# A change to a kernel

A Trainium2 kernel in raw Bass. Each change is traced through the code before it is run; then its result is given, and at the end why.

## The kernel

This version passes the check below.

~~~python
import concourse.bass as bass
from concourse import mybir
from contextlib import ExitStack
def flamingo_gated_block(nc: bass.Bass, x, ctx, g_xattn, g_ffn, conv_kernel, conv_skip,
                         router_w, gate_w, up_w, down_w, out):
    fp32 = mybir.dt.float32
    bf16 = mybir.dt.bfloat16
    f16 = mybir.dt.float16
    i32 = mybir.dt.int32
    ALU = mybir.AluOpType
    ACT = mybir.ActivationFunctionType
    AX = mybir.AxisListType
    P = 128
    B, C, L = x.shape
    H = conv_kernel.shape[0]
    D = C // H
    LB = L // P
    PAIRS = D * D
    NP = PAIRS * B
    E, _, F = gate_w.shape
    KD = L // P
    KF = F // P
    N = B * C
    FULL = N // P
    NBLK = FULL + E - 1
    TURNS = (NBLK - 1) // 2
    SURE = (FULL - 2) // 2
    assert FULL % 2 == 0 and NBLK == 2 * TURNS + 1
    EPS = 1e-5
    TR = 4
    MEAN, RSTD, COEF = L, L + 1, L + 2
    ROW = L + 3
    SKIP = 4 * N
    stack = ExitStack()
    with stack:
        def sb(name, shape, dt=fp32):
            return stack.enter_context(nc.sbuf_tensor(name, shape, dt))
        def sem(name):
            return stack.enter_context(nc.semaphore(name))
        wg = sb("wg", [P, E, KD, F])
        wu = sb("wu", [P, E, KD, F])
        wd = sb("wd", [P, E, KF, L])
        wr = sb("wr", [P, KD, E])
        xcs = sb("xcs", [P, max(2 * B * L, NBLK * ROW)])
        xs = xcs[:, 0:B * L].rearrange("p (b l) -> p b l", b=B)
        cs = xcs[:, B * L:2 * B * L].rearrange("p (b l) -> p b l", b=B)
        xb = xcs[:, 0:NBLK * ROW].rearrange("p (s r) -> p s r", r=ROW)
        kT = sb("kT", [P, H, LB, D, B])
        qT = sb("qT", [P, H, LB, D, B])
        x2T = kT[:, :, :, :, :].rearrange("p h a d b -> p (h a d b)").rearrange("p (b k c) -> p b k c", b=B, k=KD)
        toep = sb("toep", [P, H, L])
        ring = sb("ring", [P, (TR + 2) * LB * NP])
        kv = ring[:, 0:TR * LB * NP].rearrange("p (t a i j b) -> p t a i j b", t=TR, a=LB, i=D, j=D)
        prod = ring[:, TR * LB * NP:].rearrange("p (t a i j b) -> p t a i j b", t=2, a=LB, i=D, j=D)
        att = sb("att", [P, LB, H, D, B])
        qn = att[:, :, :, :, :].rearrange("p a h j b -> p (a h j b)").rearrange("p (b l) -> p b l", b=B)
        xrow = sb("xrow", [P, B, ROW])
        kpad = sb("kpad", [H, P + L])
        conv_k = sb("conv_k", [H, L])
        skip = sb("skip", [H, 1])
        ident = sb("ident", [P, P])
        tri = sb("tri", [P, P], bf16)
        ones = sb("ones", [P, P], bf16)
        ones_f = sb("ones_f", [P, P])
        wrc = sb("wrc", [P, KD, E])
        gates = sb("gates", [P, 2])
        tanhs = sb("tanhs", [P, 2])
        stats = sb("stats", [P, 2, B, 6])
        mv = sb("mv", [P, 2, B, 2])
        std = sb("std", [P, 2, B])
        rstd = sb("rstd", [P, 2, B])
        k_thr = sb("k_thr", [P, FULL])
        e_score = sb("e_score", [P, E])
        s_num = sb("s_num", [P, NBLK + 1])
        row_num = sb("row_num", [P, P])
        token = sb("token", [P, B])
        turn_num = sb("turn_num", [P, 2, TURNS])
        tri_e = sb("tri_e", [P, E, E])
        z = sb("z", [P, B, E])
        enz = sb("enz", [P, B, E])
        low = sb("low", [P, B])
        top = sb("top", [P, B])
        cand = sb("cand", [P, B, E])
        topc = sb("topc", [P, B])
        oh = sb("oh", [P, B, E], bf16)
        cmpb = sb("cmpb", [P, E, FULL])
        nblk = sb("nblk", [P, E])
        startm = sb("startm", [P, E, E])
        startb = sb("startb", [P, E])
        place = sb("place", [P, B, E])
        rank = sb("rank", [P, B])
        over = sb("over", [P, B, FULL])
        blks = sb("blks", [P, B])
        row_in = sb("row_in", [P, B])
        blk_of = sb("blk_of", [P, B])
        at_row = sb("at_row", [P, B, P], f16)
        at_blk = sb("at_blk", [P, B, 2, NBLK], f16)
        miss = sb("miss", [P, NBLK])
        fetch = sb("fetch", [P, NBLK], i32)
        store = sb("store", [P, NBLK], i32)
        cmpp = sb("cmpp", [P, 2, TURNS])
        n_blk = sb("n_blk", [P, 1])
        n_more = sb("n_more", [P, 2], i32)
        cmps = sb("cmps", [P, NBLK, E])
        blk_expert = sb("blk_expert", [P, NBLK], i32)
        cut = [0]
        def ff(n):
            cut[0] += 2 * n
            return ring[:, cut[0] - 2 * n:cut[0]].rearrange("p (t n) -> p t n", t=2)
        xn, xT, sg, hid, hT, yo = ff(L), ff(L), ff(F), ff(F), ff(F), ff(L)
        banks = stack.enter_context(nc.psum_tensor("banks", [P, 8, 512], fp32))
        bank = [banks[:, i, :] for i in range(8)]
        kpad_dram = nc.dram_tensor("kpad_dram", [H, P + L], fp32).ap()
        rows_dram = nc.dram_tensor("rows_dram", [N, ROW], fp32).ap()
        ctx_in = [sem(f"ctx_in{i}") for i in range(2)]; x_in = [sem(f"x_in{i}") for i in range(2)]; conv_in = sem("conv_in"); gates_in = sem("gates_in")
        wr_in = sem("wr_in"); wts_in = sem("wts_in")
        kpad_zero = sem("kpad_zero"); kpad_full = sem("kpad_full"); kpad_out = sem("kpad_out")
        toep_in = [sem(f"toep_in{i}") for i in range(H // TR)]
        ident_made = sem("ident_made"); ident_zero = sem("ident_zero"); consts_made = sem("consts_made")
        consts_step = sem("consts_step")
        colsum_done = sem("colsum_done"); wrc_made = sem("wrc_made")
        tanh_made = sem("tanh_made")
        ln_step = sem("ln_step"); std_made = sem("std_made"); q_made = sem("q_made")
        k_turned = sem("k_turned"); kT_made = sem("kT_made")
        q_turned = sem("q_turned"); qT_made = sem("qT_made")
        kv_made = [sem(f"kv_made{i}") for i in range(TR)]
        conv_done = [sem(f"conv_done{i}") for i in range(TR)]
        conv_read = [sem(f"conv_read{i}") for i in range(2)]
        prod_made = sem("prod_made")
        att_made = sem("att_made")
        att_turned = sem("att_turned"); x2_made = sem("x2_made"); x2_turned = sem("x2_turned"); x2T_made = sem("x2T_made"); logits_done = sem("logits_done")
        z_made = sem("z_made"); enz_made = sem("enz_made"); route_step = sem("route_step"); top_made = sem("top_made"); onehot_made = sem("onehot_made")
        counts_done = sem("counts_done"); ranks_done = sem("ranks_done"); spots_made = sem("spots_made"); slots_done = sem("slots_done")
        slots_made = sem("slots_made"); experts_made = sem("experts_made")
        rows_made = sem("rows_made"); rows_out = sem("rows_out")
        xb_in = [sem(f"xb_in{i}") for i in range(2)]
        xn_made = sem("xn_made"); xn_turned = sem("xn_turned"); xT_made = sem("xT_made")
        gate_done = sem("gate_done"); up_done = sem("up_done"); silu_made = sem("silu_made")
        hid_made = sem("hid_made"); hid_turned = sem("hid_turned"); hT_made = sem("hT_made")
        down_done = sem("down_done"); y_made = sem("y_made")
        y_out = [sem(f"y_out{i}") for i in range(2)]
        def backwards(ap):
            *outer, (step, n) = ap.ap
            return bass.AP(ap.tensor, ap.offset + step * (n - 1), [*outer, (-step, n)])
        def in_time_blocks(ap, turned=False):
            ap = ap.rearrange("p (a l) -> p a l", a=LB)
            return backwards(ap) if turned else ap
        half = B // 2
        CONSTS = 8
        block = stack.enter_context(nc.Block())
        def steps(eng, one, finish):
            one(1, 1)
            one(2, 0)
            with eng.Fori(1, SURE) as t:
                one(t * 2 + 1, 1)
                one(t * 2 + 2, 0)
            evens = eng.value_load(n_more[0:1, 0:1], min_val=SURE, max_val=TURNS)
            odds = eng.value_load(n_more[0:1, 1:2], min_val=SURE, max_val=TURNS - 1)
            with eng.Fori(SURE, TURNS - 1) as t:
                with eng.If(evens > t):
                    one(t * 2 + 1, 1)
                with eng.If(odds > t):
                    one(t * 2 + 2, 0)
            with eng.If(evens > TURNS - 1):
                one(2 * TURNS - 1, 1)
            with eng.If(evens > odds):
                finish(odds * 2 + 2, 0)
            with eng.If(odds > evens - 1):
                finish(odds * 2 + 1, 1)
        @block.sync
        def _(sp):
            sp.dma_start(conv_k[:, :], conv_kernel).then_inc(conv_in, 16)
            sp.dma_start(skip[:, :], conv_skip.rearrange("(h o) -> h o", o=1)).then_inc(conv_in, 16)
            for i in range(2):
                sp.dma_start(xs[:, i * half:(i + 1) * half], x.rearrange("b c l -> c b l")[:, i * half:(i + 1) * half]
                             ).then_inc(x_in[i], 16)
            for i in range(2):
                sp.dma_start(cs[:, i * half:(i + 1) * half],
                             ctx.rearrange("b c l -> c b l")[:, i * half:(i + 1) * half]).then_inc(ctx_in[i], 16)
            sp.wait_ge(kpad_full, 2)
            sp.wait_ge(kpad_zero, 1)
            sp.dma_start(kpad_dram, kpad[:, :]).then_inc(kpad_out, 16)
            sp.wait_ge(kpad_out, 16)
            for t in range(H // TR):
                sp.dma_start(toep[:, t * TR:(t + 1) * TR, :],
                             bass.AP(kpad_dram.tensor, t * TR * (P + L), [[1, P], [P + L, TR], [1, L]])
                             ).then_inc(toep_in[t], 16)
            with sp.Fori(0, E) as e:
                def of(w):
                    return w[:, bass.ds(e, 1)].rearrange("p o k n -> p (o k) n")
                def row(w, k):
                    return w[bass.ds(e, 1)].rearrange("o (p k) n -> p (o k) n", k=k)
                sp.dma_start(of(wg), row(gate_w, KD)).then_inc(wts_in, 16)
                sp.dma_start(of(wu), row(up_w, KD)).then_inc(wts_in, 16)
                sp.dma_start(of(wd), row(down_w, KF)).then_inc(wts_in, 16)
            sp.wait_ge(rows_made, 1)
            sp.dma_start(rows_dram.rearrange("(b c) r -> c b r", b=B), xrow[:, :, :]).then_inc(rows_out, 16)
        @block.gpsimd
        def _(pool):
            nc.gpsimd.memset(kpad[:, L:L + P], 0.0).then_inc(kpad_zero, 1)
            nc.gpsimd.memset(ident[:, :], 0.0).then_inc(ident_zero, 1)
            pool.wait_ge(ident_zero, 1)
            nc.gpsimd.affine_select(out=ident[:, :], in_=ident[:, :], compare_op=ALU.not_equal, fill=1.0, base=0,
                                    pattern=[[-1, P]], channel_multiplier=1).then_inc(ident_made, 1)
            nc.gpsimd.memset(ones_f[:, :], 1.0).then_inc(consts_step, 1)
            nc.gpsimd.memset(tri[:, :], 1.0).then_inc(consts_step, 1)
            nc.gpsimd.memset(ones[:, :], 1.0).then_inc(consts_step, 1)
            nc.gpsimd.memset(tri_e[:, :, :], 1.0).then_inc(consts_step, 1)
            pool.wait_ge(consts_step, 4)
            nc.gpsimd.affine_select(out=tri[:, :], in_=tri[:, :], compare_op=ALU.is_gt, fill=0.0, base=0,
                                    pattern=[[1, P]], channel_multiplier=-1).then_inc(consts_made, 1)
            nc.gpsimd.affine_select(out=tri_e[:, :, :], in_=tri_e[:, :, :], compare_op=ALU.is_gt, fill=0.0, base=0,
                                    pattern=[[1, E], [-1, E]], channel_multiplier=0).then_inc(consts_made, 1)
            def count(dst, pattern, base=0, per_partition=0):
                nc.gpsimd.iota(dst, pattern=pattern, base=base, channel_multiplier=per_partition,
                               allow_small_or_imprecise_dtypes=True).then_inc(consts_made, 1)
            count(k_thr[:, :], [[P, FULL]])
            count(e_score[:, :], [[-1, E]], base=E)
            count(s_num[:, :], [[1, NBLK + 1]])
            count(row_num[:, :], [[1, P]])
            count(token[:, :], [[C, B]], per_partition=1)
            count(turn_num[:, :, :], [[1, 2], [2, TURNS]], base=2)
            pool.wait_ge(kT_made, 4)
            with pool.Fori(0, H // TR) as t:
                for u in range(TR):
                    h = t * TR + u
                    pool.wait_ge(conv_done[u], t + 1)
                    for a in range(LB):
                        k = kT[:, bass.ds(h, 1), a, :, :].rearrange("p o d b -> p (o d) b")
                        nc.gpsimd.tensor_tensor(kv[:, u, a], k.unsqueeze(2).to_broadcast([P, D, D, B]),
                                                k.unsqueeze(1).to_broadcast([P, D, D, B]),
                                                ALU.mult).then_inc(kv_made[u], 1)
            def gather(s):
                if s >= 2:
                    pool.wait_ge(xb_in[s % 2], 16 * (s // 2))
                pool.indirect_dma_start(out=xb[:, s, :], out_offset=None, in_=rows_dram,
                                        in_offset=bass.IndirectOffsetOnAxis(ap=fetch[:, s:s + 1], axis=0)
                                        ).then_inc(xb_in[s % 2], 16)
            last_token = nc.gpsimd.to_reg(N - 1)
            def send(s):
                pool.wait_ge(y_made, s + 1)
                pool.indirect_dma_start(out=out, out_offset=bass.IndirectOffsetOnAxis(ap=store[:, s:s + 1], axis=0),
                                        in_=yo[:, s % 2, :], in_offset=None, bounds_check=last_token,
                                        oob_is_err=False).then_inc(y_out[s % 2], 16)
            pool.wait_ge(slots_made, 1)
            pool.wait_ge(rows_out, 16)
            for s in range(4):
                gather(s)
            pool.wait_ge(slots_made, 3)
            pool.wait_ge(experts_made, 1)
            more = [pool.value_load(n_more[0:1, 0:1], min_val=SURE, max_val=TURNS),
                    pool.value_load(n_more[0:1, 1:2], min_val=SURE, max_val=TURNS - 1)]
            def if_there(one, s):
                if s < FULL:
                    one(s)
                elif s < NBLK:
                    with pool.If(more[s % 2] > s // 2 - 1):
                        one(s)
            for s in range(NBLK):
                if_there(gather, s + 4)
                if_there(send, s)
            pool.wait_ge(y_out[0], more[0] * 16 + 16)
            pool.wait_ge(y_out[1], more[1] * 16 + 16)
        @block.scalar
        def _(act):
            act.dma_start(wr[:, :, :], router_w.rearrange("(p k) e -> p k e", k=KD)).then_inc(wr_in, 16)
            act.dma_start(gates[:, 0:1], g_xattn.partition_broadcast(P)).then_inc(gates_in, 16)
            act.dma_start(gates[:, 1:2], g_ffn.partition_broadcast(P)).then_inc(gates_in, 16)
            act.wait_ge(ln_step, 1)
            nc.scalar.activation(std[:, 0, :], std[:, 0, :], ACT.Sqrt).then_inc(std_made, 1)
            for src, dst, turned, made in ((0, kT, k_turned, kT_made), (4, qT, q_turned, qT_made)):
                for i, n in enumerate((0, 2, 1, 3)):
                    a, b0 = n // 2, (n % 2) * half
                    act.wait_ge(turned, i + 1)
                    nc.scalar.activation(dst[:, :, a, :, b0:b0 + half].rearrange("p h d b -> p b h d"),
                                         bank[src + n][:, :].rearrange("p (b h d) -> p b h d", b=half, d=D),
                                         ACT.Copy).then_inc(made, 1)
            act.wait_ge(gates_in, 32)
            nc.scalar.activation(tanhs[:, :], gates[:, :], ACT.Tanh).then_inc(tanh_made, 1)
            for n in range(4):
                act.wait_ge(x2_turned, n + 1)
                nc.scalar.activation(x2T[:, 2 * n:2 * n + 2].rearrange("p b k c -> p (b k c)"), bank[n][:, :],
                                     ACT.Copy).then_inc(x2T_made, 1)
            act.wait_ge(ln_step, 2)
            nc.scalar.activation(std[:, 1, :], std[:, 1, :], ACT.Sqrt).then_inc(std_made, 1)
            act.wait_ge(z_made, 1)
            nc.scalar.activation(enz[:, :, :], z[:, :, :], ACT.Exp, scale=-1.0).then_inc(enz_made, 1)
            def copy_xT(s, par):
                act.wait_ge(xn_turned, s + 1)
                nc.scalar.activation(xT[:, par, :], bank[4][:, par * L:par * L + L], ACT.Copy).then_inc(xT_made, 1)
            def silu(s, par):
                act.wait_ge(gate_done, s + 1)
                nc.scalar.activation(sg[:, par, :], bank[par][:, :], ACT.Silu).then_inc(silu_made, 1)
            def copy_hT(s, par):
                act.wait_ge(hid_turned, s + 1)
                nc.scalar.activation(hT[:, par, :], bank[5 + par][:, :], ACT.Copy).then_inc(hT_made, 1)
            def one(s, par):
                copy_hT(s - 1, 1 - par)
                silu(s, par)
                copy_xT(s + 1, 1 - par)
            def finish(s, par):
                copy_hT(s - 1, 1 - par)
                silu(s, par)
                copy_hT(s, par)
            copy_xT(0, 0)
            silu(0, 0)
            copy_xT(1, 1)
            act.wait_ge(experts_made, 1)
            steps(act, one, finish)
        @block.vector
        def _(dve):
            for par in range(2):
                dve.sem_inc(conv_read[par], 1)
            dve.wait_ge(conv_in, 32)
            nc.vector.tensor_copy(kpad[:, 0:L - 1], backwards(conv_k[:, 1:L])).then_inc(kpad_full, 1)
            nc.vector.tensor_tensor(kpad[:, L - 1:L], conv_k[:, 0:1], skip[:, :], ALU.add).then_inc(kpad_full, 1)
            own = [0]
            def link(ins):
                own[0] += 1
                ins.then_inc(route_step, 1)
                dve.wait_ge(route_step, own[0])
            def statistics(n):
                for b in range(B):
                    ins = nc.vector.bn_aggr(mv[:, n, b, :], stats[:, n, b, :])
                link(ins)
                nc.vector.tensor_scalar(std[:, n, :], mv[:, n, :, 1], EPS, None, ALU.add).then_inc(ln_step, 1)
                dve.wait_ge(std_made, n + 1)
                link(nc.vector.reciprocal(rstd[:, n, :], std[:, n, :]))
            for b in range(B):
                if b % half == 0:
                    dve.wait_ge(x_in[b // half], 16)
                ins = nc.vector.bn_stats(stats[:, 0, b, :], xs[:, b, :])
            link(ins)
            statistics(0)
            for b in range(B):
                nc.vector.tensor_scalar(in_time_blocks(qn[:, b, :], True), in_time_blocks(xs[:, b, :]),
                                        mv[:, 0, b, 0:1], rstd[:, 0, b:b + 1],
                                        ALU.subtract, ALU.mult).then_inc(q_made, 1)
            dve.wait_ge(colsum_done, 1)
            for k in range(KD):
                nc.vector.scalar_tensor_tensor(out=wrc[:, k, :], in0=bank[3][:, 0:E], scalar=-1.0 / L,
                                               in1=wr[:, k, :], op0=ALU.mult, op1=ALU.add).then_inc(wrc_made, 1)
            dve.wait_ge(qT_made, 4)
            with dve.Fori(0, H // TR) as t:
                for u in range(TR):
                    h = t * TR + u
                    par = u % 2
                    dve.wait_ge(conv_done[u], t + 2)
                    q = qT[:, bass.ds(h, 1), :, :, :].rearrange("p o a d b -> p (o a d) b")
                    y = banks[:, 2 * par:2 * par + 2, :].rearrange("p a (i j b) -> p (a i) j b", i=D, j=D)
                    nc.vector.tensor_tensor(prod[:, par].rearrange("p a i j b -> p (a i) j b"), y,
                                            q.unsqueeze(2).to_broadcast([P, LB * D, D, B]),
                                            ALU.mult).then_inc(conv_read[par], 1)
                    dve.wait_ge(conv_read[par], t * (TR // 2) + u // 2 + 2)
                    o = att[:, :, bass.ds(h, 1), :, :].rearrange("p a o j b -> p (a o) (j b)")
                    nc.vector.tensor_reduce(o, prod[:, par].rearrange("p a i j b -> p a (j b) i"), AX.X,
                                            ALU.add).then_inc(att_made, 1)
            dve.wait_ge(tanh_made, 1)
            for n in range(4):
                dve.wait_ge(att_turned, n + 1)
                nc.vector.scalar_tensor_tensor(
                    out=xrow[:, 2 * n:2 * n + 2, 0:L].rearrange("p b (a l) -> p b a l", a=LB),
                    in0=backwards(bank[4 + n % 3][:, :].rearrange("p (b a l) -> p b a l", b=2, a=LB)),
                    scalar=tanhs[:, 0:1], in1=xs[:, 2 * n:2 * n + 2, :].rearrange("p b (a l) -> p b a l", a=LB),
                    op0=ALU.mult, op1=ALU.add).then_inc(x2_made, 1)
            dve.wait_ge(x2_made, 4)
            for b in range(B):
                ins = nc.vector.bn_stats(stats[:, 1, b, :], xrow[:, b, 0:L])
            link(ins)
            statistics(1)
            nc.vector.tensor_copy(xrow[:, :, MEAN], mv[:, 1, :, 0])
            nc.vector.tensor_copy(xrow[:, :, RSTD], rstd[:, 1, :])
            def over_e(ap):
                return ap.unsqueeze(2).to_broadcast([P, B, E])
            def per_b(ap):
                return ap.unsqueeze(1).to_broadcast([P, B, E])
            dve.wait_ge(logits_done, 4)
            nc.vector.tensor_tensor(z[:, :, :], bank[7][:, 0:B * E].rearrange("p (b e) -> p b e", b=B),
                                    over_e(rstd[:, 1, :]), ALU.mult).then_inc(z_made, 1)
            dve.wait_ge(enz_made, 1)
            dve.wait_ge(consts_made, CONSTS)
            link(nc.vector.tensor_scalar(enz[:, :, :], enz[:, :, :], 1.0, None, ALU.add))
            link(nc.vector.tensor_reduce(low[:, :], enz[:, :, :], AX.X, ALU.min))
            link(nc.vector.tensor_tensor(cand[:, :, :], enz[:, :, :], over_e(low[:, :]), ALU.is_equal))
            nc.vector.reciprocal(top[:, :], low[:, :]).then_inc(top_made, 1)
            link(nc.vector.tensor_tensor(cand[:, :, :], cand[:, :, :], per_b(e_score[:, :]), ALU.mult))
            link(nc.vector.tensor_reduce(topc[:, :], cand[:, :, :], AX.X, ALU.max))
            nc.vector.tensor_tensor(oh[:, :, :], cand[:, :, :], over_e(topc[:, :]),
                                    ALU.is_equal).then_inc(onehot_made, 1)
            dve.wait_ge(top_made, 1)
            nc.vector.tensor_scalar(xrow[:, :, COEF], top[:, :], tanhs[:, 1:2], None, ALU.mult).then_inc(rows_made, 1)
            dve.wait_ge(ranks_done, 1)
            link(nc.vector.tensor_tensor(place[:, :, :], bank[5][:, 0:B * E].rearrange("p (b e) -> p b e", b=B),
                                         oh[:, :, :], ALU.mult))
            link(nc.vector.tensor_reduce(rank[:, :], place[:, :, :], AX.X, ALU.add))
            link(nc.vector.tensor_tensor(over[:, :, :], rank[:, :].unsqueeze(2).to_broadcast([P, B, FULL]),
                                         k_thr[:, :].unsqueeze(1).to_broadcast([P, B, FULL]), ALU.is_ge))
            link(nc.vector.tensor_reduce(blks[:, :], over[:, :, 1:FULL], AX.X, ALU.add))
            link(nc.vector.scalar_tensor_tensor(out=row_in[:, :], in0=blks[:, :], scalar=-float(P), in1=rank[:, :],
                                                op0=ALU.mult, op1=ALU.add))
            nc.vector.tensor_tensor(at_row[:, :, :], row_in[:, :].unsqueeze(2).to_broadcast([P, B, P]),
                                    row_num[:, :].unsqueeze(1).to_broadcast([P, B, P]),
                                    ALU.is_equal).then_inc(spots_made, 1)
            link(nc.vector.tensor_tensor(cmpb[:, :, :], bank[6][:, 0:E].unsqueeze(2).to_broadcast([P, E, FULL]),
                                         k_thr[:, :].unsqueeze(1).to_broadcast([P, E, FULL]), ALU.is_gt))
            link(nc.vector.tensor_reduce(nblk[:, :], cmpb[:, :, :], AX.X, ALU.add))
            link(nc.vector.tensor_tensor(startm[:, :, :], nblk[:, :].unsqueeze(1).to_broadcast([P, E, E]),
                                         tri_e[:, :, :], ALU.mult))
            link(nc.vector.tensor_reduce(startb[:, :], startm[:, :, :], AX.X, ALU.add))
            link(nc.vector.tensor_tensor(place[:, :, :], per_b(startb[:, :]), oh[:, :, :], ALU.mult))
            link(nc.vector.tensor_reduce(blk_of[:, :], place[:, :, :], AX.X, ALU.add))
            link(nc.vector.tensor_tensor(blk_of[:, :], blk_of[:, :], blks[:, :], ALU.add))
            link(nc.vector.tensor_tensor(at_blk[:, :, 1, :], blk_of[:, :].unsqueeze(2).to_broadcast([P, B, NBLK]),
                                         s_num[:, 0:NBLK].unsqueeze(1).to_broadcast([P, B, NBLK]), ALU.is_equal))
            nc.vector.tensor_tensor(at_blk[:, :, 0, :], at_blk[:, :, 1, :],
                                    token[:, :].unsqueeze(2).to_broadcast([P, B, NBLK]),
                                    ALU.mult).then_inc(spots_made, 1)
            link(nc.vector.tensor_tensor(n_blk[:, :], startb[:, E - 1:E], nblk[:, E - 1:E], ALU.add))
            link(nc.vector.tensor_tensor(cmpp[:, :, :], n_blk[:, :].unsqueeze(2).to_broadcast([P, 2, TURNS]),
                                         turn_num[:, :, :], ALU.is_gt))
            link(nc.vector.tensor_tensor(cmps[:, :, 1:E], startb[:, 1:E].unsqueeze(1).to_broadcast([P, NBLK, E - 1]),
                                         s_num[:, 0:NBLK].unsqueeze(2).to_broadcast([P, NBLK, E - 1]), ALU.is_le))
            with nc.allow_low_precision(reason="whole numbers below 2 ** 24"):
                nc.vector.tensor_reduce(n_more[:, :], cmpp[:, :, :], AX.X, ALU.add)
                nc.vector.tensor_reduce(blk_expert[:, :], cmps[:, :, 1:E], AX.X, ALU.add).then_inc(experts_made, 1)
            dve.wait_ge(slots_done, 1)
            nc.vector.tensor_copy(fetch[:, :], bank[7][:, 0:NBLK]).then_inc(slots_made, 1)
            nc.vector.tensor_scalar(miss[:, :], bank[7][:, NBLK:2 * NBLK], -float(SKIP), float(SKIP),
                                    ALU.mult, ALU.add).then_inc(slots_made, 1)
            dve.wait_ge(slots_made, 2)
            nc.vector.tensor_tensor(store[:, :], miss[:, :], bank[7][:, 0:NBLK], ALU.add).then_inc(slots_made, 1)
            def xb_at(s):
                return xb[:, s, :] if isinstance(s, int) else xb[:, bass.ds(s, 1), :].rearrange("p o r -> p (o r)")
            def normalise(s, par, arrived):
                dve.wait_ge(xb_in[par], arrived)
                nc.vector.tensor_scalar(xn[:, par, :], xb_at(s)[:, 0:L], xb_at(s)[:, MEAN:MEAN + 1],
                                        xb_at(s)[:, RSTD:RSTD + 1], ALU.subtract, ALU.mult).then_inc(xn_made, 1)
            def gated(s, par):
                dve.wait_ge(silu_made, s + 1)
                dve.wait_ge(up_done, s + 1)
                nc.vector.tensor_tensor(hid[:, par, :], sg[:, par, :], bank[2 + par][:, :],
                                        ALU.mult).then_inc(hid_made, 1)
            def combine(s, par, sent):
                dve.wait_ge(down_done, s + 1)
                if sent is not None:
                    dve.wait_ge(y_out[par], sent)
                nc.vector.scalar_tensor_tensor(out=yo[:, par, :], in0=bank[7][:, par * L:par * L + L],
                                               scalar=xb_at(s)[:, COEF:COEF + 1], in1=xb_at(s)[:, 0:L],
                                               op0=ALU.mult, op1=ALU.add).then_inc(y_made, 1)
            def one(s, par):
                normalise(s + 1, 1 - par, (s + par) * 8 + 16)
                gated(s, par)
                combine(s - 1, 1 - par, None if isinstance(s, int) and s < 3 else (s - 1 - (1 - par)) * 8)
            def finish(s, par):
                gated(s, par)
                combine(s - 1, 1 - par, (s - 1 - (1 - par)) * 8)
                combine(s, par, (s - par) * 8)
            normalise(0, 0, 16)
            normalise(1, 1, 16)
            gated(0, 0)
            dve.wait_ge(experts_made, 1)
            steps(dve, one, finish)
        @block.tensor
        def _(pe):
            for u in range(TR):
                pe.sem_inc(conv_done[u], 1)
            pe.wait_ge(ident_made, 1)
            for n in (0, 2, 1, 3):
                a, b0 = n // 2, (n % 2) * half
                pe.wait_ge(ctx_in[n % 2], 16)
                for b in range(half):
                    mm = nc.tensor.transpose(bank[n][:, b * C:b * C + C], cs[:, b0 + b, a * P:a * P + P], ident[:, :])
                mm.then_inc(k_turned, 1)
            for n in (0, 2, 1, 3):
                a, b0 = n // 2, (n % 2) * half
                pe.wait_ge(q_made, b0 + half)
                for b in range(half):
                    mm = nc.tensor.transpose(bank[4 + n][:, b * C:b * C + C], qn[:, b0 + b, a * P:a * P + P],
                                             ident[:, :])
                mm.then_inc(q_turned, 1)
            pe.wait_ge(kT_made, 4)
            pe.wait_ge(wr_in, 16)
            pe.wait_ge(consts_step, 4)
            for k in range(KD):
                mm = nc.tensor.matmul(bank[3][:, 0:E], ones_f[:, :], wr[:, k, :], start=(k == 0), stop=(k == KD - 1))
            mm.then_inc(colsum_done, 1)
            for h in range(H):
                t, u, par = h // TR, h % TR, h % 2
                pe.wait_ge(toep_in[t], 16)
                pe.wait_ge(kv_made[u], (t + 1) * LB)
                pe.wait_ge(conv_read[par], h // 2 + 1)
                if h == 1:
                    pe.wait_ge(wrc_made, KD)
                cols = [kv[:, u, a].rearrange("p i j b -> p (i j b)") for a in range(LB)]
                nc.tensor.matmul(bank[2 * par][:, :], toep[:, h, P:L], cols[0], start=True, stop=True)
                nc.tensor.matmul(bank[2 * par + 1][:, :], toep[:, h, 0:P], cols[0], start=True, stop=False)
                nc.tensor.matmul(bank[2 * par + 1][:, :], toep[:, h, P:L], cols[1], start=False,
                                 stop=True).then_inc(conv_done[u], 1)
            pe.wait_ge(att_made, H)
            for n in range(4):
                if n == 3:
                    pe.wait_ge(x2_made, 1)
                for b in range(2):
                    for a in range(LB):
                        mm = nc.tensor.transpose(bank[4 + n % 3][:, (b * LB + a) * P:(b * LB + a) * P + P],
                                                 att[:, a, :, :, 2 * n + b].rearrange("p h j -> p (h j)"),
                                                 ident[:, :])
                mm.then_inc(att_turned, 1)
            def turn_x2(n):
                pe.wait_ge(x2_made, n + 1)
                for b in range(2):
                    for k in range(KD):
                        mm = nc.tensor.transpose(bank[n][:, (b * KD + k) * P:(b * KD + k) * P + P],
                                                 xrow[:, 2 * n + b, k:L:KD], ident[:, :])
                mm.then_inc(x2_turned, 1)
            def logits(n):
                pe.wait_ge(x2T_made, n + 1)
                for b in (2 * n, 2 * n + 1):
                    for k in range(KD):
                        mm = nc.tensor.matmul(bank[7][:, b * E:b * E + E], x2T[:, b, k, :], wrc[:, k, :],
                                              start=(k == 0), stop=(k == KD - 1))
                mm.then_inc(logits_done, 1)
            turn_x2(0)
            for n in range(1, 4):
                turn_x2(n)
                logits(n - 1)
            logits(3)
            pe.wait_ge(onehot_made, 1)
            pe.wait_ge(consts_made, CONSTS)
            nc.tensor.matmul(bank[5][:, 0:B * E], tri[:, :], oh[:, :, :].rearrange("p b e -> p (b e)"),
                             start=True, stop=False)
            for k in range(1, B):
                nc.tensor.matmul(bank[5][:, k * E:B * E], ones[:, :],
                                 oh[:, 0:B - k, :].rearrange("p b e -> p (b e)"), start=False, stop=(k == B - 1))
            for b in range(B):
                mm = nc.tensor.matmul(bank[6][:, 0:E], ones[:, :], oh[:, b, :], start=(b == 0), stop=(b == B - 1))
            mm.then_inc(ranks_done, 1)
            pe.wait_ge(spots_made, 2)
            for b in range(B):
                mm = nc.tensor.matmul(bank[7][:, 0:2 * NBLK], at_row[:, b, :],
                                      at_blk[:, b, :, :].rearrange("p a s -> p (a s)"),
                                      start=(b == 0), stop=(b == B - 1))
            mm.then_inc(slots_done, 1)
            def turn_x(s, par):
                pe.wait_ge(xn_made, s + 1)
                for k in range(KD):
                    mm = nc.tensor.transpose(bank[4][:, par * L + k * P:par * L + k * P + P], xn[:, par, k::KD],
                                             ident[:, :])
                mm.then_inc(xn_turned, 1)
            def expert(s):
                at = blk_expert[0:1, s:s + 1] if isinstance(s, int) else blk_expert[0:1, bass.ds(s, 1)]
                return nc.tensor.value_load(at, min_val=0, max_val=E - 1)
            def gate_up(s, par):
                e = expert(s)
                pe.wait_ge(xT_made, s + 1)
                for w, base, done in ((wg, 0, gate_done), (wu, 2, up_done)):
                    for k in range(KD):
                        mm = nc.tensor.matmul(bank[base + par][:, :], xT[:, par, k * P:k * P + P],
                                              w[:, bass.ds(e, 1), k, :].rearrange("p o f -> p (o f)"),
                                              start=(k == 0), stop=(k == KD - 1))
                    mm.then_inc(done, 1)
            def turn_h(s, par):
                pe.wait_ge(hid_made, s + 1)
                for k in range(KF):
                    mm = nc.tensor.transpose(bank[5 + par][:, k * P:k * P + P], hid[:, par, k::KF], ident[:, :])
                mm.then_inc(hid_turned, 1)
            def down(s, par):
                e = expert(s)
                pe.wait_ge(hT_made, s + 1)
                pe.wait_ge(y_made, s)
                for k in range(KF):
                    mm = nc.tensor.matmul(bank[7][:, par * L:par * L + L], hT[:, par, k * P:k * P + P],
                                          wd[:, bass.ds(e, 1), k, :].rearrange("p o f -> p (o f)"),
                                          start=(k == 0), stop=(k == KF - 1))
                mm.then_inc(down_done, 1)
            def one(s, par):
                turn_h(s - 1, 1 - par)
                gate_up(s, par)
                turn_x(s + 1, 1 - par)
                down(s - 1, 1 - par)
            def finish(s, par):
                turn_h(s - 1, 1 - par)
                gate_up(s, par)
                down(s - 1, 1 - par)
                turn_h(s, par)
                down(s, par)
            pe.wait_ge(experts_made, 1)
            turn_x(0, 0)
            pe.wait_ge(wts_in, 16 * 3 * E)
            gate_up(0, 0)
            turn_x(1, 1)
            steps(pe, one, finish)
_INS = ['x', 'ctx_2048', 'g_xattn', 'g_ffn', 'L0_xattn_ssm_kernel', 'L0_xattn_D', 'L0_ffn_router_w',
        'L0_ffn_gate_w', 'L0_ffn_up_w', 'L0_ffn_down_w']
def kernel(**inputs):
    import numpy as _np
    import concourse.bacc as _bacc
    from concourse import mybir as _mybir
    from concourse.bass_utils import run_bass_kernel_spmd as _run
    nc = _bacc.Bacc("TRN2", target_bir_lowering=False, num_devices=1)
    arrays, args = {}, []
    for name in _INS:
        a = _np.ascontiguousarray(inputs[name])
        arrays[f"in_{name}_dram"] = a
        args.append(nc.dram_tensor(f"in_{name}_dram", a.shape, _mybir.dt.from_np(a.dtype), kind="ExternalInput").ap())
    b, c, l = inputs['x'].shape
    args.append(nc.dram_tensor("out_dram", (b * c, l), _mybir.dt.float32, kind="ExternalOutput").ap())
    flamingo_gated_block(nc, *args)
    r = _run(nc, [arrays], core_ids=[0])
    return r.results[0]["out_dram"].reshape(b, c, l)
~~~

## The check

Each version is built for the chip and then run in the instruction-level simulator with its race detector on. The run must end, and the outputs must be finite and agree with the reference within bounds. A version can fail by a data race, a semaphore race, a deadlock, NaN or inf, wrong values, a read of memory that it has not written, or a refusal by the build. The simulator fills memory that was never written with NaN and refuses most reads of bytes that still belong to an earlier tile.

## Change 1, to the kernel above

~~~diff
--- before.py
+++ after.py
@@ -64,17 +64,17 @@
         ones_f = sb("ones_f", [P, P])
         wrc = sb("wrc", [P, KD, E])
         gates = sb("gates", [P, 2])
+        spare = sb("spare", [P, 1])
         tanhs = sb("tanhs", [P, 2])
         stats = sb("stats", [P, 2, B, 6])
         mv = sb("mv", [P, 2, B, 2])
         std = sb("std", [P, 2, B])
         rstd = sb("rstd", [P, 2, B])
-        k_thr = sb("k_thr", [P, FULL])
+        k_thr = sb("k_thr", [P, NBLK + 1])
         e_score = sb("e_score", [P, E])
-        s_num = sb("s_num", [P, NBLK + 1])
         row_num = sb("row_num", [P, P])
         token = sb("token", [P, B])
-        turn_num = sb("turn_num", [P, 2, TURNS])
+        turn_row = sb("turn_row", [P, 2, TURNS])
         tri_e = sb("tri_e", [P, E, E])
         z = sb("z", [P, B, E])
         enz = sb("enz", [P, B, E])
@@ -88,9 +88,8 @@
         startm = sb("startm", [P, E, E])
         startb = sb("startb", [P, E])
         place = sb("place", [P, B, E])
-        rank = sb("rank", [P, B])
-        over = sb("over", [P, B, FULL])
-        blks = sb("blks", [P, B])
+        row_of = sb("row_of", [P, B])
+        over = sb("over", [P, B, NBLK + 1])
         row_in = sb("row_in", [P, B])
         blk_of = sb("blk_of", [P, B])
         at_row = sb("at_row", [P, B, P], f16)
@@ -99,7 +98,7 @@
         fetch = sb("fetch", [P, NBLK], i32)
         store = sb("store", [P, NBLK], i32)
         cmpp = sb("cmpp", [P, 2, TURNS])
-        n_blk = sb("n_blk", [P, 1])
+        n_row = sb("n_row", [P, 1])
         n_more = sb("n_more", [P, 2], i32)
         cmps = sb("cmps", [P, NBLK, E])
         blk_expert = sb("blk_expert", [P, NBLK], i32)
@@ -146,7 +145,7 @@
             ap = ap.rearrange("p (a l) -> p a l", a=LB)
             return backwards(ap) if turned else ap
         half = B // 2
-        CONSTS = 8
+        CONSTS = 7
         block = stack.enter_context(nc.Block())
         def steps(eng, one, finish):
             one(1, 1)
@@ -172,14 +171,14 @@
             sp.dma_start(conv_k[:, :], conv_kernel).then_inc(conv_in, 16)
             sp.dma_start(skip[:, :], conv_skip.rearrange("(h o) -> h o", o=1)).then_inc(conv_in, 16)
             for i in range(2):
-                sp.dma_start(xs[:, i * half:(i + 1) * half], x.rearrange("b c l -> c b l")[:, i * half:(i + 1) * half]
-                             ).then_inc(x_in[i], 16)
-            for i in range(2):
                 sp.dma_start(cs[:, i * half:(i + 1) * half],
                              ctx.rearrange("b c l -> c b l")[:, i * half:(i + 1) * half]).then_inc(ctx_in[i], 16)
             sp.wait_ge(kpad_full, 2)
             sp.wait_ge(kpad_zero, 1)
             sp.dma_start(kpad_dram, kpad[:, :]).then_inc(kpad_out, 16)
+            for i in range(2):
+                sp.dma_start(xs[:, i * half:(i + 1) * half], x.rearrange("b c l -> c b l")[:, i * half:(i + 1) * half]
+                             ).then_inc(x_in[i], 16)
             sp.wait_ge(kpad_out, 16)
             for t in range(H // TR):
                 sp.dma_start(toep[:, t * TR:(t + 1) * TR, :],
@@ -205,7 +204,7 @@
             nc.gpsimd.memset(ones_f[:, :], 1.0).then_inc(consts_step, 1)
             nc.gpsimd.memset(tri[:, :], 1.0).then_inc(consts_step, 1)
             nc.gpsimd.memset(ones[:, :], 1.0).then_inc(consts_step, 1)
-            nc.gpsimd.memset(tri_e[:, :, :], 1.0).then_inc(consts_step, 1)
+            nc.gpsimd.memset(tri_e[:, :, :], float(P)).then_inc(consts_step, 1)
             pool.wait_ge(consts_step, 4)
             nc.gpsimd.affine_select(out=tri[:, :], in_=tri[:, :], compare_op=ALU.is_gt, fill=0.0, base=0,
                                     pattern=[[1, P]], channel_multiplier=-1).then_inc(consts_made, 1)
@@ -214,12 +213,11 @@
             def count(dst, pattern, base=0, per_partition=0):
                 nc.gpsimd.iota(dst, pattern=pattern, base=base, channel_multiplier=per_partition,
                                allow_small_or_imprecise_dtypes=True).then_inc(consts_made, 1)
-            count(k_thr[:, :], [[P, FULL]])
+            count(k_thr[:, :], [[P, NBLK + 1]])
             count(e_score[:, :], [[-1, E]], base=E)
-            count(s_num[:, :], [[1, NBLK + 1]])
             count(row_num[:, :], [[1, P]])
             count(token[:, :], [[C, B]], per_partition=1)
-            count(turn_num[:, :, :], [[1, 2], [2, TURNS]], base=2)
+            count(turn_row[:, :, :], [[P, 2], [2 * P, TURNS]], base=2 * P)
             pool.wait_ge(kT_made, 4)
             with pool.Fori(0, H // TR) as t:
                 for u in range(TR):
@@ -266,23 +264,28 @@
             act.dma_start(wr[:, :, :], router_w.rearrange("(p k) e -> p k e", k=KD)).then_inc(wr_in, 16)
             act.dma_start(gates[:, 0:1], g_xattn.partition_broadcast(P)).then_inc(gates_in, 16)
             act.dma_start(gates[:, 1:2], g_ffn.partition_broadcast(P)).then_inc(gates_in, 16)
-            act.wait_ge(ln_step, 1)
-            nc.scalar.activation(std[:, 0, :], std[:, 0, :], ACT.Sqrt).then_inc(std_made, 1)
-            for src, dst, turned, made in ((0, kT, k_turned, kT_made), (4, qT, q_turned, qT_made)):
+            def copy_turned(src, dst, turned, made):
                 for i, n in enumerate((0, 2, 1, 3)):
                     a, b0 = n // 2, (n % 2) * half
                     act.wait_ge(turned, i + 1)
                     nc.scalar.activation(dst[:, :, a, :, b0:b0 + half].rearrange("p h d b -> p b h d"),
                                          bank[src + n][:, :].rearrange("p (b h d) -> p b h d", b=half, d=D),
                                          ACT.Copy).then_inc(made, 1)
+            def root(n, b0, b1, i):
+                act.wait_ge(ln_step, i)
+                nc.scalar.activation(std[:, n, b0:b1], std[:, n, b0:b1], ACT.Sqrt).then_inc(std_made, 1)
+            copy_turned(0, kT, k_turned, kT_made)
+            root(0, 0, half, 1)
+            root(0, half, B, 2)
+            copy_turned(4, qT, q_turned, qT_made)
             act.wait_ge(gates_in, 32)
             nc.scalar.activation(tanhs[:, :], gates[:, :], ACT.Tanh).then_inc(tanh_made, 1)
+            nc.scalar.activation(spare[:, :], std[:, 0, 0:1], ACT.Sqrt)
             for n in range(4):
                 act.wait_ge(x2_turned, n + 1)
                 nc.scalar.activation(x2T[:, 2 * n:2 * n + 2].rearrange("p b k c -> p (b k c)"), bank[n][:, :],
                                      ACT.Copy).then_inc(x2T_made, 1)
-            act.wait_ge(ln_step, 2)
-            nc.scalar.activation(std[:, 1, :], std[:, 1, :], ACT.Sqrt).then_inc(std_made, 1)
+            root(1, 0, B, 3)
             act.wait_ge(z_made, 1)
             nc.scalar.activation(enz[:, :, :], z[:, :, :], ACT.Exp, scale=-1.0).then_inc(enz_made, 1)
             def copy_xT(s, par):
@@ -314,28 +317,29 @@
             dve.wait_ge(conv_in, 32)
             nc.vector.tensor_copy(kpad[:, 0:L - 1], backwards(conv_k[:, 1:L])).then_inc(kpad_full, 1)
             nc.vector.tensor_tensor(kpad[:, L - 1:L], conv_k[:, 0:1], skip[:, :], ALU.add).then_inc(kpad_full, 1)
-            own = [0]
+            own, roots = [0], [0]
             def link(ins):
                 own[0] += 1
                 ins.then_inc(route_step, 1)
                 dve.wait_ge(route_step, own[0])
-            def statistics(n):
-                for b in range(B):
+            def statistics(n, rows, b0, b1):
+                for b in range(b0, b1):
+                    ins = nc.vector.bn_stats(stats[:, n, b, :], rows[:, b, 0:L])
+                link(ins)
+                for b in range(b0, b1):
                     ins = nc.vector.bn_aggr(mv[:, n, b, :], stats[:, n, b, :])
                 link(ins)
-                nc.vector.tensor_scalar(std[:, n, :], mv[:, n, :, 1], EPS, None, ALU.add).then_inc(ln_step, 1)
-                dve.wait_ge(std_made, n + 1)
-                link(nc.vector.reciprocal(rstd[:, n, :], std[:, n, :]))
-            for b in range(B):
-                if b % half == 0:
-                    dve.wait_ge(x_in[b // half], 16)
-                ins = nc.vector.bn_stats(stats[:, 0, b, :], xs[:, b, :])
-            link(ins)
-            statistics(0)
-            for b in range(B):
-                nc.vector.tensor_scalar(in_time_blocks(qn[:, b, :], True), in_time_blocks(xs[:, b, :]),
-                                        mv[:, 0, b, 0:1], rstd[:, 0, b:b + 1],
-                                        ALU.subtract, ALU.mult).then_inc(q_made, 1)
+                nc.vector.tensor_scalar(std[:, n, b0:b1], mv[:, n, b0:b1, 1], EPS, None, ALU.add).then_inc(ln_step, 1)
+                roots[0] += 1
+                dve.wait_ge(std_made, roots[0])
+                link(nc.vector.reciprocal(rstd[:, n, b0:b1], std[:, n, b0:b1]))
+            for i in range(2):
+                dve.wait_ge(x_in[i], 16)
+                statistics(0, xs, i * half, (i + 1) * half)
+                for b in range(i * half, (i + 1) * half):
+                    nc.vector.tensor_scalar(in_time_blocks(qn[:, b, :], True), in_time_blocks(xs[:, b, :]),
+                                            mv[:, 0, b, 0:1], rstd[:, 0, b:b + 1],
+                                            ALU.subtract, ALU.mult).then_inc(q_made, 1)
             dve.wait_ge(colsum_done, 1)
             for k in range(KD):
                 nc.vector.scalar_tensor_tensor(out=wrc[:, k, :], in0=bank[3][:, 0:E], scalar=-1.0 / L,
@@ -364,10 +368,7 @@
                     scalar=tanhs[:, 0:1], in1=xs[:, 2 * n:2 * n + 2, :].rearrange("p b (a l) -> p b a l", a=LB),
                     op0=ALU.mult, op1=ALU.add).then_inc(x2_made, 1)
             dve.wait_ge(x2_made, 4)
-            for b in range(B):
-                ins = nc.vector.bn_stats(stats[:, 1, b, :], xrow[:, b, 0:L])
-            link(ins)
-            statistics(1)
+            statistics(1, xrow, 0, B)
             nc.vector.tensor_copy(xrow[:, :, MEAN], mv[:, 1, :, 0])
             nc.vector.tensor_copy(xrow[:, :, RSTD], rstd[:, 1, :])
             def over_e(ap):
@@ -390,43 +391,43 @@
             dve.wait_ge(top_made, 1)
             nc.vector.tensor_scalar(xrow[:, :, COEF], top[:, :], tanhs[:, 1:2], None, ALU.mult).then_inc(rows_made, 1)
             dve.wait_ge(ranks_done, 1)
-            link(nc.vector.tensor_tensor(place[:, :, :], bank[5][:, 0:B * E].rearrange("p (b e) -> p b e", b=B),
-                                         oh[:, :, :], ALU.mult))
-            link(nc.vector.tensor_reduce(rank[:, :], place[:, :, :], AX.X, ALU.add))
-            link(nc.vector.tensor_tensor(over[:, :, :], rank[:, :].unsqueeze(2).to_broadcast([P, B, FULL]),
-                                         k_thr[:, :].unsqueeze(1).to_broadcast([P, B, FULL]), ALU.is_ge))
-            link(nc.vector.tensor_reduce(blks[:, :], over[:, :, 1:FULL], AX.X, ALU.add))
-            link(nc.vector.scalar_tensor_tensor(out=row_in[:, :], in0=blks[:, :], scalar=-float(P), in1=rank[:, :],
-                                                op0=ALU.mult, op1=ALU.add))
-            nc.vector.tensor_tensor(at_row[:, :, :], row_in[:, :].unsqueeze(2).to_broadcast([P, B, P]),
-                                    row_num[:, :].unsqueeze(1).to_broadcast([P, B, P]),
-                                    ALU.is_equal).then_inc(spots_made, 1)
             link(nc.vector.tensor_tensor(cmpb[:, :, :], bank[6][:, 0:E].unsqueeze(2).to_broadcast([P, E, FULL]),
-                                         k_thr[:, :].unsqueeze(1).to_broadcast([P, E, FULL]), ALU.is_gt))
+                                         k_thr[:, 0:FULL].unsqueeze(1).to_broadcast([P, E, FULL]), ALU.is_gt))
             link(nc.vector.tensor_reduce(nblk[:, :], cmpb[:, :, :], AX.X, ALU.add))
             link(nc.vector.tensor_tensor(startm[:, :, :], nblk[:, :].unsqueeze(1).to_broadcast([P, E, E]),
                                          tri_e[:, :, :], ALU.mult))
             link(nc.vector.tensor_reduce(startb[:, :], startm[:, :, :], AX.X, ALU.add))
-            link(nc.vector.tensor_tensor(place[:, :, :], per_b(startb[:, :]), oh[:, :, :], ALU.mult))
-            link(nc.vector.tensor_reduce(blk_of[:, :], place[:, :, :], AX.X, ALU.add))
-            link(nc.vector.tensor_tensor(blk_of[:, :], blk_of[:, :], blks[:, :], ALU.add))
-            link(nc.vector.tensor_tensor(at_blk[:, :, 1, :], blk_of[:, :].unsqueeze(2).to_broadcast([P, B, NBLK]),
-                                         s_num[:, 0:NBLK].unsqueeze(1).to_broadcast([P, B, NBLK]), ALU.is_equal))
+            link(nc.vector.tensor_tensor(place[:, :, :], bank[5][:, 0:B * E].rearrange("p (b e) -> p b e", b=B),
+                                         per_b(startb[:, :]), ALU.add))
+            link(nc.vector.tensor_tensor(place[:, :, :], place[:, :, :], oh[:, :, :], ALU.mult))
+            link(nc.vector.tensor_reduce(row_of[:, :], place[:, :, :], AX.X, ALU.add))
+            link(nc.vector.tensor_tensor(over[:, :, :], row_of[:, :].unsqueeze(2).to_broadcast([P, B, NBLK + 1]),
+                                         k_thr[:, :].unsqueeze(1).to_broadcast([P, B, NBLK + 1]), ALU.is_ge))
+            link(nc.vector.tensor_reduce(blk_of[:, :], over[:, :, 1:NBLK], AX.X, ALU.add))
+            link(nc.vector.scalar_tensor_tensor(out=row_in[:, :], in0=blk_of[:, :], scalar=-float(P), in1=row_of[:, :],
+                                                op0=ALU.mult, op1=ALU.add))
+            nc.vector.tensor_tensor(at_blk[:, :, 1, :], over[:, :, 0:NBLK], over[:, :, 1:NBLK + 1],
+                                    ALU.subtract).then_inc(spots_made, 1)
+            nc.vector.tensor_tensor(at_row[:, :, :], row_in[:, :].unsqueeze(2).to_broadcast([P, B, P]),
+                                    row_num[:, :].unsqueeze(1).to_broadcast([P, B, P]),
+                                    ALU.is_equal).then_inc(spots_made, 1)
+            dve.wait_ge(spots_made, 1)
             nc.vector.tensor_tensor(at_blk[:, :, 0, :], at_blk[:, :, 1, :],
                                     token[:, :].unsqueeze(2).to_broadcast([P, B, NBLK]),
                                     ALU.mult).then_inc(spots_made, 1)
-            link(nc.vector.tensor_tensor(n_blk[:, :], startb[:, E - 1:E], nblk[:, E - 1:E], ALU.add))
-            link(nc.vector.tensor_tensor(cmpp[:, :, :], n_blk[:, :].unsqueeze(2).to_broadcast([P, 2, TURNS]),
-                                         turn_num[:, :, :], ALU.is_gt))
+            link(nc.vector.scalar_tensor_tensor(out=n_row[:, :], in0=nblk[:, E - 1:E], scalar=float(P),
+                                                in1=startb[:, E - 1:E], op0=ALU.mult, op1=ALU.add))
+            nc.vector.tensor_tensor(cmpp[:, :, :], n_row[:, :].unsqueeze(2).to_broadcast([P, 2, TURNS]),
+                                    turn_row[:, :, :], ALU.is_gt)
             link(nc.vector.tensor_tensor(cmps[:, :, 1:E], startb[:, 1:E].unsqueeze(1).to_broadcast([P, NBLK, E - 1]),
-                                         s_num[:, 0:NBLK].unsqueeze(2).to_broadcast([P, NBLK, E - 1]), ALU.is_le))
-            with nc.allow_low_precision(reason="whole numbers below 2 ** 24"):
-                nc.vector.tensor_reduce(n_more[:, :], cmpp[:, :, :], AX.X, ALU.add)
-                nc.vector.tensor_reduce(blk_expert[:, :], cmps[:, :, 1:E], AX.X, ALU.add).then_inc(experts_made, 1)
+                                         k_thr[:, 0:NBLK].unsqueeze(2).to_broadcast([P, NBLK, E - 1]), ALU.is_le))
             dve.wait_ge(slots_done, 1)
             nc.vector.tensor_copy(fetch[:, :], bank[7][:, 0:NBLK]).then_inc(slots_made, 1)
             nc.vector.tensor_scalar(miss[:, :], bank[7][:, NBLK:2 * NBLK], -float(SKIP), float(SKIP),
                                     ALU.mult, ALU.add).then_inc(slots_made, 1)
+            with nc.allow_low_precision(reason="whole numbers below 2 ** 24"):
+                nc.vector.tensor_reduce(n_more[:, :], cmpp[:, :, :], AX.X, ALU.add)
+                nc.vector.tensor_reduce(blk_expert[:, :], cmps[:, :, 1:E], AX.X, ALU.add).then_inc(experts_made, 1)
             dve.wait_ge(slots_made, 2)
             nc.vector.tensor_tensor(store[:, :], miss[:, :], bank[7][:, 0:NBLK], ALU.add).then_inc(slots_made, 1)
             def xb_at(s):
@@ -535,7 +536,7 @@
             for b in range(B):
                 mm = nc.tensor.matmul(bank[6][:, 0:E], ones[:, :], oh[:, b, :], start=(b == 0), stop=(b == B - 1))
             mm.then_inc(ranks_done, 1)
-            pe.wait_ge(spots_made, 2)
+            pe.wait_ge(spots_made, 3)
             for b in range(B):
                 mm = nc.tensor.matmul(bank[7][:, 0:2 * NBLK], at_row[:, b, :],
                                       at_blk[:, b, :, :].rearrange("p a s -> p (a s)"),
~~~

### Trace

1. Hunks in order.
 - Buffers: `spare` [P,1] is added. `k_thr` grows to NBLK+1 columns. `s_num`, `rank`, `blks`, `n_blk`, `turn_num` go; `row_of`, `n_row`, `turn_row` come. `over` becomes [P,B,NBLK+1].
 - `CONSTS` goes from 8 to 7.
 - SP: the `xs` loads move after the ctx loads and the kpad store.
 - Pool: `tri_e` is filled with 128; `k_thr` and `turn_row` are counted in rows.
 - ACT: the kT copies precede the first Sqrt; the first Sqrt is split in halves; a Sqrt into `spare` is added; the `ln_step` waits become 1, 2, 3.
 - DVE: `statistics` runs per half, with a `roots` counter.
 - DVE routing: reordered, rows instead of blocks, three `spots_made` increments; the `n_more`/`blk_expert` reduces move after `slots_done`.
 - PE: waits `spots_made` 3.

2. Shapes. L=256 (LB=2, KD=2), B=8, C=128, half=4, and a 512-column bank gives D=8, H=16. N=1024, FULL=8. E is not printed; for E=8, NBLK=15, TURNS=7, SURE=3. The growth in bytes is `over` 256 more, `k_thr` 32 more and `spare` 4, against about 130 freed. That is small: the large buffers (96 KiB weights, 16 xcs, 16 kT/qT, 16 toep, 24 ring, 8 att, 8 xrow) plus roughly 11 KiB of the rest come to about 195 KiB at E=8, well below 208.

3. Can SP stall before `xs`? It waits `kpad_full` 2 and `kpad_zero` 1. DVE increments `kpad_full` twice after only `conv_in` 32, whose DMAs SP has already issued, and before DVE waits for `x_in`. Pool's first instruction gives `kpad_zero`. SP proceeds. Each half of `xs` keeps its own semaphore, `x_in[i]`, and each DMA adds its full 16, so the wait is for landed data.

4. Does the new ACT order form a cycle? ACT first waits `k_turned` 1 to 4. PE makes these from `ctx_in` and `ident_made`, with no need of ACT or DVE. ACT then waits `ln_step` 1. DVE raises it after `x_in[0]` and waits `std_made` 1, which `root(0, 0, half, 1)` gives. DVE makes four `qn` rows (`q_made` 4), then the second half: `ln_step` 2, `std_made` 2, `q_made` 8. PE waits `q_made` at 4, 4, 8, 8 for n = 0, 2, 1, 3, and ACT copies in that order. The third use, `statistics(1, xrow, 0, B)`, raises `ln_step` to 3; `root(1, 0, B, 3)` answers, and `roots[0]` is 3. The counts match and no cycle appears.

5. Inside `statistics`: is a result read too early? The Trainium skill warns that DVE's drain does not make a same-engine read-after-write safe, so a semaphore is needed. The last `bn_stats` is linked before `bn_aggr`; the last `bn_aggr` is linked before the EPS add; `std_made` precedes the reciprocal, which is linked; then `qn` is written. The skill states DVE's queue is strict FIFO, so the last increment covers the earlier instructions of the row. Half 2 writes other columns of `stats`, `mv`, `std`, `rstd`. `rows[:, b, 0:L]` is the whole row in `xs` and excludes MEAN, RSTD and COEF in `xrow`.

6. `spare`: it reads `std[:, 0, 0:1]`, written by an earlier ACT Sqrt. Is that ordered? `std_made` 1 released DVE, DVE made `q_made`, PE made `q_turned`, and ACT waited `q_turned` 4 before the Tanh. The bytes are written and ordered. Later writes go to `std[:, 1, :]`. Nothing reads `spare`, and its input is a positive root, so no NaN arises.

7. Constants. Two affine_selects plus `k_thr`, `e_score`, `row_num`, `token`, `turn_row` make seven `consts_made` increments. `CONSTS = 7` covers all for DVE and PE. The `tri_e` memset still counts in the four of `consts_step`.

8. Start rows. `cmpb` compares bank 6 with `k_thr[:, 0:FULL]` = 0..896, so `nblk` is the block count as before. `startm` multiplies by 128 below the diagonal, so `startb` is the starting row. Both are linked. The operands from banks 5 and 6 are one PSUM input each, and `ranks_done` covers both banks.

9. Row to block. `place` = rank + `startb`, then times `oh` in place, linked each time; `row_of` is the global row, at most 15·128−1 = 1919. `over[s]` is 1 when row ≥ 128s, s = 0..15. Trial row 0: over = 1,0,…; `blk_of` 0; difference 1 at s=0. Row 300: over is 1 at s = 0..2; `blk_of` = 2; difference 1 only at s=2; `row_in` 44. Row 1919: over is 1 at s = 0..14, and 1920 is not reached; `blk_of` sums columns 1..14 to 14; difference 1 at s=14; `row_in` 127. All are exact in fp32, and in f16 for 0/1 and tokens up to 1023.

10. `spots_made`: could a wait pass on the wrong increment? Order on DVE: `at_blk[..1..]` (1), `at_row` (2), wait 1, `at_blk[..0..]` (3). All increments come from one FIFO engine, so value 1 can only mean the difference has finished; a value of 2 means it too. PE's wait for 3 covers both operands. `row_in` and `over` were linked before use.

11. Turn counts. `n_row` = 128·`nblk` + `startb` and is linked. `turn_row` = 256 + 128i + 256t; comparing 128·n against it equals n > 2 + i + 2t, the old test. `cmps` compares `startb` with 128s, again the old test. `cmpp` carries no link; is `n_more` safe? `cmps` follows on the same FIFO and is linked, and `slots_done` is waited afterwards, so `cmpp` has completed.

12. Does moving `experts_made` block anyone? `slots_done` needs only `spots_made` 3; PE reaches its `experts_made` wait after that matmul. Pool needs `slots_made` 1, then 3, then `experts_made`. DVE passes `slots_made` 2 from its own two increments. ACT's wait lies after `silu(0, 0)`. `n_more` precedes `blk_expert` on DVE, whose increment covers both.

13. Bank 7: `store` still reads it after `experts_made` lets PE on. PE's next bank 7 write is `down`, behind `hT_made`, behind `hid_made`, which DVE issues after `store`. Banks 5 and 6 are likewise rewritten only by `turn_h`, after `hid_made`. Closed.

14. Leftover names: `s_num`, `rank`, `blks`, `n_blk` and `turn_num` appear in no remaining line. The new operands are ordinary SBUF tiles starting at partition 0, so no two DVE inputs start in different quadrants.

15. Weighing. No fault was met. The riskiest new access is the read of `at_blk[:, :, 1, :]` one instruction after its write; `dve.wait_ge(spots_made, 1)` closes it. Next is the unlinked `cmpp`, closed by the linked `cmps`. The version is expected to pass.

Verdict before the run: it passes the check (chance of passing: 91 in 100).

### Result

The version passed the check.

## Why change 1 passed

A near version failed with a data race:

~~~text
RaceCondition: Single-core race (core 0)
READ(at_blk) without proper synchronization with prior op WRITE(at_blk) which is DVE instruction #110, but this READ is only synchronized with DVE instructions through #109.
Prior Instruction I-772 : DVE TensorTensor wait:S[spots_made]>=1 out=[dt.float16@at_blk_set:[[240, 128], [30, 8], [1, 15]]] in=[dt.float16@at_blk_set+15:[[240, 128], [30, 8], [1, 15]], dt.float32@token_set:[[8, 128], [1, 8], [0, 15]]] op=AluOpType.mult  update:S[spots_made]++1
[cut]
~~~

From that version to this one:

~~~diff
--- before.py
+++ after.py
@@ -537,5 +537,5 @@
                 mm = nc.tensor.matmul(bank[6][:, 0:E], ones[:, :], oh[:, b, :], start=(b == 0), stop=(b == B - 1))
             mm.then_inc(ranks_done, 1)
-            pe.wait_ge(spots_made, 2)
+            pe.wait_ge(spots_made, 3)
             for b in range(B):
                 mm = nc.tensor.matmul(bank[7][:, 0:2 * NBLK], at_row[:, b, :],
~~~

The riskiest place is the count on `spots_made`. The old code had two increments, the last on the `at_blk[:, :, 0, :]` product, so `pe.wait_ge(spots_made, 2)` covered both matmul operands. The change adds a third: the subtract into `at_blk[:, :, 1, :]`, then `at_row`, then the product. Value 2 now means that the subtract and `at_row` have finished, but not the product. `pe.wait_ge(spots_made, 3)` keeps the matmul behind the product.

The near version differs only in that wait, left at 2. Its message fits: the unordered write is DVE #110, I-772, a mult that waits `S[spots_made]>=1` and writes `at_blk_set` at offset 0, while the READ is ordered only through #109. #109 is likely the `at_row` compare, the increment just before. The cut message does not print the reader; likely it is the PE matmul into `bank[7][:, 0:2 * NBLK]`.

The rule comes from the code's counts and the message: where one engine makes a semaphore's increments in order, a wait that is to cover the last producer must reach at least the number of increments up to and including that producer's own. On a chip (not run) the early matmul could read token values not yet written. Within DVE, `dve.wait_ge(spots_made, 1)` orders the product after the subtract, and a Trainium skill page says DVE's drain does not make a read safe in the instruction right after the write, though one intervening DVE op removed the stale reads measured there. Here the `at_row` compare stands between; a run without that wait is not shown.

The trace in hindsight. The forecast was right. Step 10 decided it: three increments in order on DVE and "PE's wait for 3 covers both operands". The near run bears this out. Step 15 put the DVE wait for 1 first and left out the PE wait. Its "one instruction after its write" is also false: the `at_row` compare stands between, so the product is the second instruction after the subtract.

Step 2 is false in "about 130 freed": `s_num` frees 64 bytes and `blks` 32, 96 in all, since `row_of`, `n_row` and `turn_row` match the sizes of what they replace. The sum stays far below the limit. That step assumed E=8; the message's strides 240 and 30 with count 15 confirm NBLK=15, hence E=8.

The pass settles, for the simulator, the doubts over ACT order, the unlinked `cmpp` and the later `experts_made`.

To carry over. When a change adds an increment to a semaphore that another engine waits on, recount the increments in issue order and check that the wait's number reaches the last write of every operand the waiter reads.
